# A change to a kernel

A Trainium2 kernel in Tile for eight cores. Each change is traced through the code before it is run; then its result is given, and at the end why.

## The inputs

From the reference program:

~~~python
kernel_name = 'mk_xattn_ffn_d1_seqx_r8_830582'
~~~

The reference program's inputs, by name, type and shape, before any split over the cores:

~~~text
x: bfloat16 [128, 64, 128]
ctx_1024: bfloat16 [128, 64, 128]
L0_xattn_Wq: bfloat16 [128, 128]
L0_xattn_bq: bfloat16 [128]
L0_xattn_Wk: bfloat16 [128, 128]
L0_xattn_bk: bfloat16 [128]
L0_xattn_Wv: bfloat16 [128, 128]
L0_xattn_bv: bfloat16 [128]
L0_xattn_Wo: bfloat16 [128, 128]
L0_xattn_bo: bfloat16 [128]
L0_ffn_weight: bfloat16 [128, 128]
L0_ffn_bias: bfloat16 [128]
L0_ffn_so_conv_w: bfloat16 [32, 4]
L0_ffn_so_conv_b: bfloat16 [32]
L0_ffn_so_gamma: bfloat16 [32]
L0_ffn_so_beta: bfloat16 [32]
L0_ffn_so_lin_w: bfloat16 [128, 32]
L0_ffn_so_lin_b: bfloat16 [128]
L0_ffn_si_conv_w: bfloat16 [32, 4]
L0_ffn_si_conv_b: bfloat16 [32]
L0_ffn_si_gamma: bfloat16 [32]
L0_ffn_si_beta: bfloat16 [32]
L0_ffn_si_lin_w: bfloat16 [128, 32]
L0_ffn_si_lin_b: bfloat16 [128]
~~~

## The kernel

This version passes the check below.

~~~python
import ml_dtypes
import numpy as np
from concourse import mybir
F32 = mybir.dt.float32
BF16 = mybir.dt.bfloat16
ACTF = mybir.ActivationFunctionType
ALU = mybir.AluOpType
AX = mybir.AxisListType
EPS = 1e-5
NEG = -3.0e38
SAFE = 1.0e30
def input_shard_spec():
    return {
        "x": (("core_a", "core_b", "hbm"), None, None),
        "ctx_1024": (("core_a", "core_b", "hbm"), None, None),
    }
def _const_bf16():
    ident = np.eye(128, dtype=np.float32)
    ones_row = np.zeros((128, 128), np.float32)
    ones_row[0] = 1.0
    return np.concatenate([ident, ones_row], axis=1).astype(ml_dtypes.bfloat16)
def _const_f32():
    d = np.arange(128)
    mq = ((d[:, None] // 8) % 4 == np.arange(4)[None, :]).astype(np.float32)
    mb = (d[:, None] // 64 == np.arange(2)[None, :]).astype(np.float32)
    mbr = ((d[:, None] // 32) % 2 == np.arange(2)[None, :]).astype(np.float32)
    m4 = (d[:, None] // 4 == np.arange(32)[None, :]).astype(np.float32)
    return np.concatenate([mq, mb, mbr, m4], axis=1)
def _const_late():
    d = np.arange(128)
    fold = (d[:, None] % 64 == d[None, :] % 64).astype(np.float32) / 16.0
    ident = np.eye(128, dtype=np.float32)
    one = np.ones((128, 128), np.float32)
    epsr = np.tile(np.array([[0.0, EPS / 8.0]], np.float32), (128, 8))
    return np.concatenate([fold, ident, one, epsr], axis=1)
def kernel(tc, ins, outs):
    nc = tc.nc
    x, ctx, out = ins["x"], ins["ctx_1024"], outs[0]
    groups = [list(range(8))]
    d_cb = nc.inline_tensor(_const_bf16(), name="d_cb")
    d_cf = nc.inline_tensor(_const_f32(), name="d_cf")
    d_cl = nc.inline_tensor(_const_late(), name="d_cl")
    PE = nc.tensor
    isq = 1.0 / float(np.sqrt(np.float32(8.0)))
    def row(n):
        return ins[n].rearrange("(o d) -> o d", o=1)
    with (
        tc.sbuf_pool(name="w", bufs=1) as wp,
        tc.sbuf_pool(name="big", bufs=1) as bp,
        tc.sbuf_pool(name="work", bufs=3) as kp,
        tc.psum_pool(name="ps", bufs=2) as pp,
    ):
        x_sb = bp.tile([128, 4, 2, 128], BF16, name="x_sb")
        c_sb = bp.tile([128, 8, 128], BF16, name="c_sb")
        cb = wp.tile([128, 256], BF16, name="cb")
        cf = wp.tile([128, 40], F32, name="cf")
        cl = wp.tile([128, 400], F32, name="cl")
        wq = [wp.tile([128, 128], BF16, name="w_" + n) for n in "qkvo"]
        wff = wp.tile([128, 128], BF16, name="wff")
        lin = wp.tile([128, 2, 2, 32], BF16, name="lin")
        rowsA = wp.tile([3, 128], BF16, name="rowsA")
        rowsB = wp.tile([4, 128], BF16, name="rowsB")
        lrow = wp.tile([1, 512], BF16, name="lrow")
        every = wp.tile([128, 8, 2], F32, name="every")
        gath = bp.tile([128, 3, 8, 256], BF16, name="gath")
        gath3 = bp.tile([64, 2, 8, 256], BF16, name="gath3")
        xv = x.rearrange("(G b) (p tt) d -> G (b p) tt d", G=4, tt=2).rearrange("G p tt d -> p G tt d")
        cv = ctx.rearrange("(T b) k d -> T (b k) d", b=2).rearrange("T p d -> p T d")
        nc.scalar.dma_start(out=cb[:], in_=d_cb[:, :])
        nc.sync.dma_start(out=x_sb[:, 0:2, :, :], in_=xv[:, 0:2, :, :])
        nc.sync.dma_start(out=x_sb[:, 2, :, :], in_=xv[:, 2, :, :])
        nc.sync.dma_start(
            out=x_sb[:, 3, :, :],
            in_=x.rearrange("(G b) s d -> G (b s) d", G=4)[3].rearrange("(tt p) d -> p tt d", tt=2))
        nc.scalar.dma_start(out=c_sb[:, 0:4, :], in_=cv[:, 0:4, :])
        nc.sync.dma_start(out=wq[1][:], in_=ins["L0_xattn_Wk"][:, :])
        nc.sync.dma_start(out=wq[0][:], in_=ins["L0_xattn_Wq"][:, :])
        nc.sync.dma_start(out=cf[:], in_=d_cf[:, :])
        nc.sync.dma_start(out=wq[2][:], in_=ins["L0_xattn_Wv"][:, :])
        g = nc.gpsimd
        for i, n in enumerate(["bq", "bk", "bv"]):
            g.dma_start(out=rowsA[i : i + 1, :], in_=row("L0_xattn_" + n))
        nc.sync.dma_start(out=c_sb[:, 4:8, :], in_=cv[:, 4:8, :])
        nc.sync.dma_start(out=wq[3][:], in_=ins["L0_xattn_Wo"][:, :])
        for i, n in enumerate(["so", "si"]):
            g.dma_start(out=rowsB[0:1, i * 32 : i * 32 + 32], in_=row(f"L0_ffn_{n}_gamma"))
            g.dma_start(out=rowsB[1:2, i * 32 : i * 32 + 32], in_=row(f"L0_ffn_{n}_beta"))
            g.dma_start(out=rowsB[2 + i : 3 + i, :], in_=ins[f"L0_ffn_{n}_conv_w"].rearrange("(o g) f -> o (g f)", o=1))
        nc.sync.dma_start(out=lrow[:, 384:512], in_=row("L0_xattn_bo"))
        nc.sync.dma_start(out=cl[:], in_=d_cl[:, :])
        nc.sync.dma_start(out=wff[:], in_=ins["L0_ffn_weight"][:, :])
        for i, n in enumerate(["so", "si"]):
            nc.sync.dma_start(out=lin[:, 0, i, :], in_=ins[f"L0_ffn_{n}_lin_w"][:, :])
            nc.sync.dma_start(out=lrow[:, i * 128 : i * 128 + 128], in_=row(f"L0_ffn_{n}_lin_b"))
        nc.sync.dma_start(out=lrow[:, 256:384], in_=row("L0_ffn_bias"))
        ident, ones1 = cb[:, 0:128], cb[0:1, 128:256]
        c_mq, c_mb, c_mbr, c_m4 = cf[:, 0:4], cf[:, 4:6], cf[:, 6:8], cf[:, 8:40]
        c_fold, c_idf, c_one1, c_eps = cl[:, 0:128], cl[:, 128:256], cl[0:1, 256:384], cl[0:1, 384:400]
        ET = mybir.EngineType
        with (
            tc.collective(replica_groups=groups, shared_outs=[every[:], gath[:], gath3[:]], sems=6) as cc,
            tc.manual_schedule(engines={ET.PE, ET.DVE, ET.Activation, ET.Pool}),
        ):
            V, A, P = nc.vector, nc.scalar, nc.gpsimd
            A.preload_act_table(ACTF.Sqrt)
            warm = wp.tile([128, 128], BF16, name="warm")
            V.memset(warm[:], 0.0)
            wm_ps = pp.tile([128, 128], F32, name="wm_ps", tag="av")
            def spin(n):
                for _ in range(n):
                    PE.matmul(wm_ps[:], warm[:], warm[:], start=True, stop=True)
            spin(34)
            epsc = wp.tile([128, 1], F32, name="epsc")
            V.memset(epsc[:], EPS)
            onec = wp.tile([128, 1], BF16, name="onec")
            V.memset(onec[:], 1.0)
            half = wp.tile([128, 4], F32, name="half")
            V.memset(half[:], -0.5)
            st1 = bp.tile([128, 8, 6], F32, name="st1")
            mv1 = bp.tile([128, 8, 2], F32, name="mv1")
            rs1 = bp.tile([128, 8], F32, name="rs1")
            ve1 = bp.tile([128, 4], F32, name="ve1")
            xn1 = bp.tile([128, 8, 128], BF16, name="xn1")
            x8 = x_sb[:].rearrange("p a b d -> p (a b) d")
            wT = wp.tile([128, 4, 128], BF16, name="wT")
            ctxT = bp.tile([128, 8, 128], BF16, name="ctxT")
            kT = bp.tile([128, 1024], BF16, name="kT")
            vall = bp.tile([128, 8, 16, 2, 9], BF16, name="vall")
            xnT = bp.tile([128, 8, 128], BF16, name="xnT")
            qT = bp.tile([128, 1024], BF16, name="qT")
            qbd = bp.tile([128, 4, 1024], BF16, name="qbd")
            colsA = wp.tile([128, 3], F32, name="colsA")
            for b2 in range(2):
                P.tensor_copy(
                    vall[:, :, :, b2, 8].rearrange("p a b -> p (a b)"), c_mb[:, b2 : b2 + 1].broadcast_to([128, 128]))
            def stats1(r):
                for i in r:
                    V.bn_stats(st1[:, i, :], x8[:, i, :])
            def aggr1(r):
                for i in r:
                    V.bn_aggr(mv1[:, i, :], st1[:, i, :])
            def apply1(r):
                for i in r:
                    V.tensor_scalar(xn1[:, i, :], x8[:, i, :], mv1[:, i, 0:1], rs1[:, i : i + 1], ALU.subtract, ALU.mult)
            def wtr(i):
                t = pp.tile([128, 128], BF16, name="wT_ps", tag="mm")
                PE.transpose(t[:], wq[i][:], ident)
                return lambda f=A.copy: f(wT[:, i, :], t[:])
            def ctx_tr(hf):
                t = pp.tile([128, 4, 128], BF16, name="t_ps", tag="mm")
                for i in range(4):
                    PE.transpose(t[:, i, :], c_sb[:, hf * 4 + i, :], ident)
                d = ctxT[:, hf * 4 : hf * 4 + 4, :]
                return (lambda: A.copy(d, t[:])) if hf == 0 else (lambda: V.tensor_copy(d, t[:]))
            def x_tr(hf):
                t = pp.tile([128, 4, 128], BF16, name="xt_ps", tag="mm")
                for i in range(4):
                    PE.transpose(t[:, i, :], xn1[:, hf * 4 + i, :], ident)
                return lambda: V.tensor_copy(xnT[:, hf * 4 : hf * 4 + 4, :], t[:])
            def k_proj(hf):
                t = pp.tile([128, 512], F32, name="k_ps", **({"tag": "sc", "bufs": 3} if hf == 0 else {"tag": "mm"}))
                PE.matmul(t[:], wT[:, 1, :], ctxT[:, hf * 4 : hf * 4 + 4, :], start=True, stop=True)
                return lambda: A.activation(kT[:, hf * 512 : hf * 512 + 512], t[:], ACTF.Identity, bias=colsA[:, 1:2])
            def v_proj(hf):
                t = pp.tile([128, 4, 128], F32, name="v_ps", tag="mm")
                for i in range(4):
                    PE.matmul(t[:, i, :], ctxT[:, hf * 4 + i, :], wT[:, 2, :], start=True, stop=True)
                src = t[:].rearrange("p t (h e) -> p t h e", e=8)
                d = vall[:, hf * 4 : hf * 4 + 4, :, :, :]
                return (
                    lambda: A.activation(d[:, :, :, 0, 0:8], src, ACTF.Copy, scale=c_mb[:, 0:1]),
                    (lambda: V.tensor_scalar(d[:, :, :, 1, 0:8], src, c_mb[:, 1:2], None, ALU.mult)) if hf == 0 else
                    (lambda: A.activation(d[:, :, :, 1, 0:8], src, ACTF.Copy, scale=c_mb[:, 1:2])),
                )
            def q_proj(G, n):
                t = pp.tile([128, 256 * n], F32, name="q_ps", **({"tag": "sc", "bufs": 3} if G < 2 else {"tag": "mm"}))
                for i in range(n):
                    src = xnT[:, (G + i) * 2 : (G + i) * 2 + 2, :]
                    PE.matmul(
                        t[:, i * 256 : i * 256 + 256], wT[:, 0, :],
                        src if G + i == 3 else src.rearrange("d t p -> d p t"), start=True, stop=True)
                cs = slice(G * 256, (G + n) * 256)
                def ev():
                    if G == 0:
                        V.tensor_scalar(qT[:, cs], t[:], colsA[:, 0:1], None, ALU.add)
                    else:
                        A.activation(qT[:, cs], t[:], ACTF.Identity, bias=colsA[:, 0:1])
                def mask():
                    for j in range(4):
                        V.tensor_scalar(qbd[:, j, cs], qT[:, cs], c_mq[:, j : j + 1], None, ALU.mult)
                return ev, mask
            oT = bp.tile([128, 4, 256], BF16, name="oT")
            rl4 = bp.tile([128, 4, 32], F32, name="rl4")
            chk = bp.tile([128, 4, 32], BF16, name="chk")
            flag = wp.tile([1, 1], mybir.dt.int32, name="flag")
            xb = bp.tile([128, 4, 2, 128], F32, name="xb")
            x1 = bp.tile([128, 4, 2, 128], F32, name="x1")
            fx = bp.tile([128, 4, 2, 2, 128], BF16, name="fx")
            xn2T = bp.tile([128, 4, 2, 128], BF16, name="xn2T")
            xc_ps = pp.tile([128, 512], F32, name="xc_ps", tag="xc", bufs=1)
            bst = bp.tile([128, 2, 6], F32, name="bst")
            cmat = wp.tile([128, 2, 32], BF16, name="cmat")
            S = {}
            def scores(G, pair):
                for gq in pair:
                    S["sc", G, gq] = pp.tile([128, 512], F32, name="sc", tag="sc", bufs=3)
                for T2 in range(2):
                    for gq in pair:
                        for b2 in range(2):
                            c0 = G * 256 + T2 * 128 + b2 * 64
                            pr = slice(gq * 32, gq * 32 + 32)
                            PE.matmul(
                                S["sc", G, gq][b2 * 64 : b2 * 64 + 64, T2 * 256 : T2 * 256 + 256],
                                kT[pr, c0 : c0 + 64], qbd[pr, :, c0 : c0 + 64],
                                start=True, stop=True, tile_position=(gq * 32, b2 * 64))
            def ex(G, gq):
                pt = kp.tile([128, 2, 4, 64], BF16, name="pt", tag="pt", bufs=6)
                A.activation(pt[:].rearrange("p b c d -> p (b c d)"), S["sc", G, gq][:], ACTF.Exp, scale=isq)
                S["pt", G, gq] = pt
            def avmm(G, pair):
                if pair == QA:
                    S["av", G] = pp.tile([128, 2, 2, 8, 9], F32, name="av", tag="av")
                for T2 in range(2):
                    for j in range(4):
                        for gq in pair:
                            h2, hp = gq // 2, (gq % 2) * 4 + j
                            PE.matmul(
                                S["av", G][h2 * 64 : h2 * 64 + 64, T2, :, hp, :], S["pt", G, gq][:, T2, j, :],
                                vall[:, G * 2 + T2, gq * 4 + j, :, :], start=True, stop=True,
                                tile_position=(0, h2 * 64))
            QA, QB = (0, 2), (1, 3)
            def norm_o(G):
                rl = rl4[:, G, :]
                o = kp.tile([128, 2, 2, 8, 8], BF16, name="o", tag="o")
                avv = S["av", G][:].rearrange("p a b c e -> p (a b c) e")
                V.reciprocal(rl, avv[:, :, 8])
                V.tensor_tensor(
                    o[:].rearrange("p a b c e -> p (a b c) e"), avv[:, :, 0:8],
                    rl.unsqueeze(2).broadcast_to([128, 32, 8]), ALU.mult)
                V.tensor_tensor(chk[:, G, :], rl, avv[:, :, 8], ALU.add)
                S["o", G] = o
            def otr(G):
                oT_ps = pp.tile([128, 256], F32, name="oT_ps", tag="mm")
                for T2 in range(2):
                    for b2 in range(2):
                        for h2 in range(2):
                            c0 = T2 * 128 + b2 * 64
                            PE.matmul(
                                oT_ps[h2 * 64 : h2 * 64 + 64, c0 : c0 + 64],
                                S["o", G][:, T2, b2, :, :].rearrange("p a b -> p (a b)"),
                                ident[:, h2 * 64 : h2 * 64 + 64], start=True, stop=True, tile_position=(0, h2 * 64))
                return lambda: A.copy(oT[:, G, :], oT_ps[:])
            def wo(G):
                t = pp.tile([128, 2, 128], F32, name="wo_ps", tag="mm")
                for tt in range(2):
                    src = oT[:, G, tt * 128 : tt * 128 + 128] if G == 3 else (
                        oT[:, G, :].rearrange("p (a b) -> p a b", b=2)[:, :, tt])
                    PE.matmul(t[:, tt, :], src, wT[:, 3, :], start=True, stop=True)
                return lambda: V.tensor_tensor(x1[:, G, :, :], t[:], xb[:, G, :, :], ALU.add)
            def ln2a(G):
                st = kp.tile([128, 2, 6], F32, name="st2", tag="st2")
                mv = kp.tile([128, 2, 2], F32, name="mv2", tag="mv2")
                ve = kp.tile([128, 2], F32, name="ve2", tag="ve2")
                rs = kp.tile([128, 2], F32, name="rs2", tag="rs2")
                for i in range(2):
                    V.bn_stats(st[:, i, :], x1[:, G, i, :])
                for i in range(2):
                    V.bn_aggr(mv[:, i, :], st[:, i, :])
                V.tensor_scalar(ve[:], mv[:, :, 1], EPS, None, ALU.add)
                P.tensor_tensor(rs[:], ve[:], half[:, 0:2], ALU.pow)
                S["ln2", G] = mv, rs
            def ln2b(G):
                mv, rs = S["ln2", G]
                for i in range(2):
                    V.tensor_scalar(
                        fx[:, G, i, 1, :], x1[:, G, i, :], mv[:, i, 0:1], rs[:, i : i + 1], ALU.subtract, ALU.mult)
            def x2tr(G):
                t = pp.tile([128, 2, 128], BF16, name="x2t_ps", tag="mm")
                for tt in range(2):
                    PE.transpose(t[:, tt, :], fx[:, G, tt, 1, :], ident)
                return lambda: A.copy(xn2T[:, G, :, :], t[:])
            def conv(G):
                hf = G // 2
                hs = slice(hf * 64, hf * 64 + 64)
                cs = slice((G % 2) * 256, (G % 2) * 256 + 256)
                PE.matmul(
                    xc_ps[hs, cs], cmat[:].rearrange("p a b -> p (a b)"),
                    xn2T[:, G, :, :].rearrange("p a b -> p (a b)"), start=True, stop=True, tile_position=(0, hf * 64))
                return lambda: V.bn_stats(bst[hs, G % 2, :], xc_ps[hs, cs])
            stats1(range(0, 4))
            aggr1(range(0, 4))
            A.activation(rs1[:, 0:4], mv1[:, 0:4, 1], ACTF.Sqrt, bias=epsc[:])
            ev_c0 = ctx_tr(0)
            ev_c0()
            stats1(range(4, 6))
            V.reciprocal(rs1[:, 0:4], rs1[:, 0:4])
            e1 = wtr(1)
            e1()
            e0 = wtr(0)
            e0()
            spin(4)
            apply1(range(0, 4))
            stats1(range(6, 8))
            aggr1(range(4, 8))
            A.activation(rs1[:, 4:8], mv1[:, 4:8, 1], ACTF.Sqrt, bias=epsc[:])
            ev_k0 = k_proj(0)
            ev_x0 = x_tr(0)
            ca_ps = pp.tile([128, 3], BF16, name="ca_ps", tag="av")
            PE.transpose(ca_ps[:], rowsA[:], ident[0:3, 0:3])
            ev_x0()
            V.tensor_copy(colsA[:], ca_ps[:])
            ev_k0()
            A.preload_act_table(ACTF.Exp)
            e2 = wtr(2)
            e2(V.tensor_copy)
            spin(6)
            ev_q0, mask0 = q_proj(0, 1)
            ev_q1, mask1 = q_proj(1, 1)
            ev_q0()
            ev_q1()
            mask0()
            va, vb = v_proj(0)
            spin(8)
            e3 = wtr(3)
            e3(V.tensor_copy)
            scores(0, QA)
            ex(0, 0)
            va()
            spin(6)
            scores(0, (1,))
            mask1()
            ev_c1 = ctx_tr(1)
            spin(6)
            V.reciprocal(rs1[:, 4:8], rs1[:, 4:8])
            apply1(range(4, 8))
            ex(0, 2)
            vb()
            ex(0, 1)
            scores(0, (3,))
            spin(4)
            ev_x1 = x_tr(1)
            ev_x1()
            ev_c1()
            bvb = wp.tile([128, 128], BF16, name="bvb")
            P.tensor_copy(bvb[:], colsA[:, 2:3].broadcast_to([128, 128]))
            avmm(0, QA)
            scores(1, QA)
            bo_ps = pp.tile([128, 128], F32, name="bo_ps", tag="mm")
            PE.matmul(bo_ps[:], ones1, lrow[:, 384:512], start=True, stop=False)
            PE.matmul(bo_ps[:], bvb[:], wT[:, 3, :], start=False, stop=True)
            bo2 = wp.tile([128, 128], F32, name="bo2")
            V.tensor_copy(bo2[:], bo_ps[:])
            for G in range(4):
                P.tensor_tensor(
                    xb[:, G, :, :], x_sb[:, G, :, :], bo2[:].unsqueeze(1).broadcast_to([128, 2, 128]), ALU.add)
                if G == 1:
                    P.tensor_copy(rowsB[0:2, 64:128], rowsB[0:2, 0:64])
            ex(0, 3)
            ev_q2, mask2 = q_proj(2, 2)
            avmm(0, QB)
            ex(1, 0)
            scores(1, QB)
            norm_o(0)
            ex(1, 2)
            ev_q2()
            mask2()
            ev_k1 = k_proj(1)
            ex(1, 1)
            avmm(1, QA)
            ev_k1()
            ot = otr(0)
            ex(1, 3)
            va, vb = v_proj(1)
            ot()
            scores(2, QA)
            x1e = wo(0)
            colsB = wp.tile([128, 4], F32, name="colsB")
            x2e = None
            for W in range(2, 5):
                avmm(W - 1, QB)
                if W == 4:
                    norm_o(3)
                x1e()
                ln2a(W - 2)
                if W < 4:
                    ex(W, 0)
                    scores(W, QB)
                if W == 2:
                    va()
                    vb()
                if x2e:
                    x2e()
                    cv = conv(W - 3)
                if W < 4:
                    ex(W, 2)
                    norm_o(W - 1)
                    avmm(W, QA)
                    ex(W, 1)
                if W < 3:
                    scores(W + 1, QA)
                if W < 4:
                    ex(W, 3)
                ot = otr(W - 1)
                ot()
                if x2e:
                    cv()
                else:
                    cb_ps = pp.tile([128, 4], BF16, name="cb_ps", tag="mm")
                    PE.transpose(cb_ps[:], rowsB[:], ident[0:4, 0:4])
                    V.tensor_copy(colsB[:], cb_ps[:])
                ln2b(W - 2)
                x1e = wo(W - 1)
                spin(2)
                x2e = x2tr(W - 2)
                if W == 2:
                    for br in range(2):
                        V.tensor_scalar(cmat[:, br, :], c_m4, colsB[:, 2 + br : 3 + br], None, ALU.mult)
            ck_ps = pp.tile([1, 128], F32, name="ck_ps", tag="av")
            PE.matmul(ck_ps[:], onec[:], chk[:].rearrange("p a b -> p (a b)"), start=True, stop=True)
            cks = wp.tile([1, 1], F32, name="cks")
            V.tensor_reduce(cks[:], ck_ps[:], axis=AX.X, op=ALU.add)
            V.tensor_scalar(flag[:], cks[:], SAFE, None, ALU.is_le)
            safe = nc.values_load(flag[:], engines=[ET.PE, ET.DVE, ET.Activation, ET.Pool], min_val=0, max_val=1)
            x1e()
            ln2a(3)
            x2e()
            cv = conv(2)
            cv()
            ln2b(3)
            x2e = x2tr(3)
            x2e()
            cv = conv(3)
            cv()
            with tc.If(safe == 0, preferred_fallthrough_block=False):
                for G in range(4):
                    for gq in range(4):
                        pr = slice(gq * 32, gq * 32 + 32)
                        s_t = pp.tile([128, 8, 64], F32, name="s_t", tag="sc", bufs=3)
                        for T2 in range(2):
                            for b2 in range(2):
                                c0 = G * 256 + T2 * 128 + b2 * 64
                                for j in range(4):
                                    PE.matmul(
                                        s_t[b2 * 64 : b2 * 64 + 64, T2 * 4 + j, :], qbd[pr, j, c0 : c0 + 64],
                                        kT[pr, c0 : c0 + 64], start=True, stop=True, tile_position=(gq * 32, b2 * 64))
                        rm = kp.tile([128, 8], F32, name="rm", tag="rm")
                        V.tensor_reduce(rm[:], s_t[:], axis=AX.X, op=ALU.max)
                        sd = kp.tile([128, 8, 64], F32, name="sd", tag="sd", bufs=2)
                        V.tensor_tensor(sd[:], s_t[:], rm[:].unsqueeze(2).broadcast_to([128, 8, 64]), ALU.subtract)
                        se = kp.tile([128, 8, 64], BF16, name="se", tag="se", bufs=2)
                        A.activation(se[:], sd[:], ACTF.Exp, scale=isq)
                        e_ps = pp.tile([128, 8, 64], F32, name="e_ps", tag="sc", bufs=3)
                        for i in range(8):
                            for b2 in range(2):
                                PE.matmul(
                                    e_ps[b2 * 64 : b2 * 64 + 64, i, :], se[:, i, :], ident[:, b2 * 64 : b2 * 64 + 64],
                                    start=True, stop=True, tile_position=(0, b2 * 64))
                        pt = kp.tile([128, 2, 4, 64], BF16, name="pt", tag="pt", bufs=6)
                        V.tensor_copy(pt[:].rearrange("p a b c -> p (a b) c"), e_ps[:])
                        S["pt", G, gq] = pt
                    avmm(G, QA)
                    avmm(G, QB)
                    norm_o(G)
                    otr(G)()
                    wo(G)()
                    ln2a(G)
                    ln2b(G)
                    x2tr(G)()
                    conv(G)()
            bmv = kp.tile([128, 2], F32, name="bmv", tag="bmv")
            V.bn_aggr(bmv[:], bst[:].rearrange("p a b -> p (a b)"))
            pay = wp.tile([128, 2], F32, name="pay")
            A.mul(pay[:, 0:1], bmv[:, 0:1], -1.0)
            V.scalar_tensor_tensor(pay[:, 1:2], bmv[:, 0:1], bmv[:, 0:1], bmv[:, 1:2], ALU.mult, ALU.add)
            inc = cc.remote_dma_broadcast_einops(every[:], pay[:], remote_sem=cc.sems[5], repeat="R p f -> S p R f")
            cc.wait_inc(cc.sems[5], inc, acquire=[every[:]])
            A.preload_act_table(ACTF.Gelu)
            P.tensor_copy(lin[:, 1, :, :], lin[:, 0, :, :])
            lt_ps = pp.tile([128, 128], BF16, name="lt_ps", tag="mm")
            PE.transpose(lt_ps[:], lin[:].rearrange("c a b g -> c (a b g)"), ident)
            LIN = wp.tile([128, 2, 128], BF16, name="LIN")
            for br in range(2):
                V.tensor_scalar(LIN[:, br, :], lt_ps[:], c_mbr[:, br : br + 1], None, ALU.mult)
            def full(G):
                fu_ps = pp.tile([128, 2, 128], F32, name="fu_ps", tag="sc", bufs=3)
                for tt in range(2):
                    PE.matmul(fu_ps[:, tt, :], xn2T[:, G, tt, :], wff[:], start=True, stop=True)
                (V.tensor_copy if G == 0 else A.copy)(fx[:, G, :, 0, :], fu_ps[:])
            for G in range(3):
                full(G)
            s_ps = pp.tile([128, 8, 2], F32, name="s_ps", tag="av")
            s2 = s_ps[:].rearrange("p a b -> p (a b)")
            PE.matmul(s2, c_one1, c_eps, start=True, stop=False)
            PE.matmul(s2, c_fold, every[:].rearrange("p a b -> p (a b)"), start=False, stop=True)
            full(3)
            sm = kp.tile([128, 2], F32, name="sm", tag="sm")
            V.tensor_reduce(sm[:], s_ps[:].rearrange("p r s -> p s r"), axis=AX.X, op=ALU.add)
            vv = kp.tile([128, 1], F32, name="vv", tag="vv")
            V.scalar_tensor_tensor(vv[:], sm[:, 0:1], sm[:, 0:1], sm[:, 1:2], ALU.mult, ALU.subtract)
            V.tensor_scalar(vv[:], vv[:], -1.0, EPS, ALU.mult, ALU.max)
            rstd = kp.tile([128, 1], F32, name="rstd", tag="rstd")
            P.tensor_tensor(rstd[:], vv[:], half[:, 0:1], ALU.pow)
            scl = kp.tile([128, 1], F32, name="scl", tag="scl")
            V.tensor_tensor(scl[:], rstd[:], colsB[:, 0:1], ALU.mult)
            shf = kp.tile([128, 1], F32, name="shf", tag="shf")
            V.scalar_tensor_tensor(shf[:], scl[:], sm[:, 0:1], colsB[:, 1:2], ALU.mult, ALU.add)
            xa = bp.tile([128, 512], BF16, name="xa")
            for cs in (slice(0, 128), slice(128, 512)):
                A.activation(xa[:, cs], xc_ps[:, cs], ACTF.Gelu, bias=shf[:], scale=scl[:])
            y = bp.tile([128, 3, 2, 128], BF16, name="y")
            y3 = bp.tile([64, 2, 256], BF16, name="y3")
            ov = out.rearrange("(R G b) (p t) d -> G (b p) R (t d)", R=8, G=4, t=2)
            ov3 = out.rearrange("(R G b) s d -> G R (b s) d", R=8, G=4)[3].rearrange(
                "R (tt p par) d -> tt p R (par d)", tt=2, par=2)
            lgs = bp.tile([128, 8, 2, 128], F32, name="lgs")
            mx = bp.tile([128, 8, 2, 32], F32, name="mx")
            nm = bp.tile([128, 8, 2], F32, name="nm")
            ll = bp.tile([128, 8, 2], F32, name="ll")
            rl = bp.tile([128, 8, 2], F32, name="rl8")
            T = {}
            def logits(t):
                hf = t // 4
                c0 = (t % 4) * 128
                lg = pp.tile([128, 256], F32, name="lg", tag="sc", bufs=3)
                PE.matmul(lg[:], ones1, lrow[:, 0:256], start=True, stop=False)
                PE.matmul(
                    lg[:], xa[hf * 64 : hf * 64 + 64, c0 : c0 + 128],
                    LIN[hf * 64 : hf * 64 + 64, :, :].rearrange("p a b -> p (a b)"),
                    start=False, stop=True, tile_position=(hf * 64, 0))
                d = lgs[:, t, :, :].rearrange("p a b -> p (a b)")
                return (lambda: V.tensor_copy(d, lg[:])) if t == 0 else (lambda: A.copy(d, lg[:]))
            def vmax(t, r):
                for br in (1, 0):
                    V.max(mx[:, t, br, r * 8 : r * 8 + 8], lgs[:, t, br, :] if r == 0 else T["wk", t, br][:])
            def vrep(t, r):
                for br in (1, 0):
                    if r == 0:
                        T["wk", t, br] = kp.tile([128, 128], F32, name="wk", tag="wk", bufs=4)
                    wk = T["wk", t, br]
                    V.match_replace(
                        wk[:], mx[:, t, br, r * 8 : r * 8 + 8], lgs[:, t, br, :] if r == 0 else wk[:], NEG)
            def exps(t):
                A.mul(nm[:, t, :], mx[:, t, :, 0], -1.0)
                e = kp.tile([128, 2, 128], F32, name="e", tag="e")
                for br in (1, 0):
                    A.activation(
                        e[:, br, :], lgs[:, t, br, :], ACTF.Exp, bias=nm[:, t, br : br + 1],
                        accum_out=ll[:, t, br : br + 1])
                T["e", t] = e
            def efm(t):
                ef = kp.tile([128, 2, 128], F32, name="ef", tag="ef")
                P.tensor_tensor(ef[:], T["e", t][:], fx[:, t // 2, t % 2, :, :], ALU.mult)
                T["ef", t] = ef
            def diag(t):
                dg = kp.tile([128, 2, 128], BF16, name="dg", tag="dg")
                for br in (1, 0):
                    A.mul(dg[:, br, :], ident, rl[:, t, br : br + 1])
                T["dg", t] = dg
            def gate_pool(t):
                gm = kp.tile([128, 2, 128], BF16, name="gm", tag="gm")
                mk = kp.tile([128, 2, 128], F32, name="mk", tag="mk")
                for br in (1, 0):
                    P.tensor_scalar(mk[:, br, :], lgs[:, t, br, :], mx[:, t, br, 31:32], None, ALU.is_ge)
                if t == 6:
                    efm(7)
                P.tensor_tensor(gm[:], mk[:], T["ef", t][:], ALU.mult)
                T["gm", t] = gm
            def gate_dve(t, br):
                if br == 1:
                    T["gm", t] = kp.tile([128, 2, 128], BF16, name="gm", tag="gm")
                V.scalar_tensor_tensor(
                    T["gm", t][:, br, :], lgs[:, t, br, :], mx[:, t, br, 31:32], T["ef", t][:, br, :],
                    ALU.is_ge, ALU.mult)
            def fin(t):
                G, tt = t // 2, t % 2
                gm, dg = T["gm", t], T["dg", t]
                last = G == 3
                y_ps = pp.tile([64, 2, 128] if last else [128, 1, 128], F32, name="y_ps", tag="mm")
                xt_ps = pp.tile([128, 128], F32, name="xst_ps", tag="av")
                def acc(lhsT, rhs, start=False, stop=False):
                    for par in range(2 if last else 1):
                        w = lhsT.rearrange("p (a b) -> p a b", b=2)[:, :, par] if last else lhsT
                        PE.matmul(y_ps[:, par, :], w, rhs, start=start, stop=stop and (par == 1 or not last))
                if last:
                    for par in range(2):
                        sl = lambda m: m.rearrange("p (a b) -> p a b", b=2)[:, :, par]
                        PE.matmul(y_ps[:, par, :], sl(c_idf), x1[:, G, tt, :], start=par == 0, stop=False)
                        PE.matmul(y_ps[:, par, :], sl(ones1), lrow[:, 256:384], start=False, stop=False)
                else:
                    acc(c_idf, x1[:, G, tt, :], start=True)
                    acc(ones1, lrow[:, 256:384])
                PE.matmul(xt_ps[:], gm[:, 1, :], dg[:, 1, :], start=True, stop=True)
                xsT = kp.tile([128, 128], BF16, name="xsT", tag="xsT")
                A.copy(xsT[:], xt_ps[:])
                if last:
                    acc(xsT[:], wff[:])
                    if t == 7:
                        vmax7so()
                    acc(dg[:, 0, :], gm[:, 0, :], stop=True)
                    return lambda: A.copy(y3[:, tt, :].rearrange("p (a b) -> p a b", a=2), y_ps[:])
                acc(dg[:, 0, :], gm[:, 0, :])
                acc(xsT[:], wff[:], stop=True)
                return lambda: A.copy(y[:, G, tt, :], y_ps[:, 0, :])
            def send(G):
                inc = cc.remote_dma_broadcast_einops(
                    gath[:, G, :, :], y[:, G, :, :].rearrange("p a b -> p (a b)"), remote_sem=cc.sems[G],
                    repeat="R p f -> S p R f")
                cc.wait_inc(cc.sems[G], inc, acquire=[gath[:, G, :, :]])
                nc.sync.dma_start(out=ov[G], in_=gath[:, G, :, :])
            def send3(tt):
                inc = cc.remote_dma_broadcast_einops(
                    gath3[:, tt, :, :], y3[:, tt, :], remote_sem=cc.sems[3 + tt], repeat="R p f -> S p R f")
                cc.wait_inc(cc.sems[3 + tt], inc, acquire=[gath3[:, tt, :, :]])
                nc.sync.dma_start(out=ov3[tt], in_=gath3[:, tt, :, :])
            cp0 = logits(0)
            cp0()
            cp1 = logits(1)
            cp1()
            A.preload_act_table(ACTF.Exp)
            for t in range(8):
                vmax(t, 0)
                exps(t)
                vrep(t, 0)
                vmax(t, 1)
                if t + 2 < 8:
                    logits(t + 2)()
                if t > 0:
                    gate_pool(t - 1)
                    yev = fin(t - 1)
                if t < 7:
                    efm(t)
                vrep(t, 1)
                vmax(t, 2)
                vrep(t, 2)
                V.reciprocal(rl[:, t, :], ll[:, t, :])
                diag(t)
                if t > 0:
                    yev()
                    if t == 7:
                        send3(0)
                    elif t % 2 == 0:
                        send(t // 2 - 1)
                if t < 7:
                    vmax(t, 3)
            V.max(mx[:, 7, 1, 24:32], T["wk", 7, 1][:])
            gate_dve(7, 1)
            def vmax7so():
                V.max(mx[:, 7, 0, 24:32], T["wk", 7, 0][:])
                gate_dve(7, 0)
            fin(7)()
            send3(1)
~~~

## The check

Each version is built for the chip and then run in the instruction-level simulator with its race detector on. The run must end, and the outputs must be finite and agree with the reference within bounds. A version can fail by a data race, a semaphore race, a deadlock, NaN or inf, wrong values, a read of memory that it has not written, or a refusal by the build. The simulator fills memory that was never written with NaN and refuses most reads of bytes that still belong to an earlier tile. Tile gives a tile its slot at its first write; tiles of one tag take their slots in the order in which the code first writes them, while other ready work may be reordered; a deadlock over slots is found when the kernel is built.

## Change 1, to the kernel above

~~~diff
--- before.py
+++ after.py
@@ -185,12 +185,15 @@
                         V.tensor_scalar(qT[:, cs], t[:], colsA[:, 0:1], None, ALU.add)
                     else:
                         A.activation(qT[:, cs], t[:], ACTF.Identity, bias=colsA[:, 0:1])
-                def mask():
-                    for j in range(4):
-                        V.tensor_scalar(qbd[:, j, cs], qT[:, cs], c_mq[:, j : j + 1], None, ALU.mult)
+                def mask(eng, js, g):
+                    gs = slice(g * 256, g * 256 + 256)
+                    for j in js:
+                        eng.tensor_scalar(qbd[:, j, gs], qT[:, gs], c_mq[:, j : j + 1], None, ALU.mult)
                 return ev, mask
             oT = bp.tile([128, 4, 256], BF16, name="oT")
             rl4 = bp.tile([128, 4, 32], F32, name="rl4")
+            mv2 = bp.tile([128, 4, 2, 2], F32, name="mv2")
+            rs2 = bp.tile([128, 4, 2], F32, name="rs2")
             chk = bp.tile([128, 4, 32], BF16, name="chk")
             flag = wp.tile([1, 1], mybir.dt.int32, name="flag")
             xb = bp.tile([128, 4, 2, 128], F32, name="xb")
@@ -259,18 +262,17 @@
                 return lambda: V.tensor_tensor(x1[:, G, :, :], t[:], xb[:, G, :, :], ALU.add)
             def ln2a(G):
                 st = kp.tile([128, 2, 6], F32, name="st2", tag="st2")
-                mv = kp.tile([128, 2, 2], F32, name="mv2", tag="mv2")
+                mv = mv2[:, G, :, :]
                 ve = kp.tile([128, 2], F32, name="ve2", tag="ve2")
-                rs = kp.tile([128, 2], F32, name="rs2", tag="rs2")
+                rs = rs2[:, G, :]
                 for i in range(2):
                     V.bn_stats(st[:, i, :], x1[:, G, i, :])
                 for i in range(2):
                     V.bn_aggr(mv[:, i, :], st[:, i, :])
                 V.tensor_scalar(ve[:], mv[:, :, 1], EPS, None, ALU.add)
-                P.tensor_tensor(rs[:], ve[:], half[:, 0:2], ALU.pow)
-                S["ln2", G] = mv, rs
+                P.tensor_tensor(rs, ve[:], half[:, 0:2], ALU.pow)
             def ln2b(G):
-                mv, rs = S["ln2", G]
+                mv, rs = mv2[:, G, :, :], rs2[:, G, :]
                 for i in range(2):
                     V.tensor_scalar(
                         fx[:, G, i, 1, :], x1[:, G, i, :], mv[:, i, 0:1], rs[:, i : i + 1], ALU.subtract, ALU.mult)
@@ -318,7 +320,7 @@
             ev_q1, mask1 = q_proj(1, 1)
             ev_q0()
             ev_q1()
-            mask0()
+            mask0(V, range(4), 0)
             va, vb = v_proj(0)
             spin(8)
             e3 = wtr(3)
@@ -326,111 +328,122 @@
             scores(0, QA)
             ex(0, 0)
             va()
-            spin(6)
             scores(0, (1,))
-            mask1()
-            ev_c1 = ctx_tr(1)
-            spin(6)
             V.reciprocal(rs1[:, 4:8], rs1[:, 4:8])
             apply1(range(4, 8))
+            mask1(V, range(4), 1)
+            spin(6)
+            ev_x1 = x_tr(1)
             ex(0, 2)
+            scores(0, (3,))
+            ev_c1 = ctx_tr(1)
+            ev_x1()
             vb()
             ex(0, 1)
-            scores(0, (3,))
-            spin(4)
-            ev_x1 = x_tr(1)
-            ev_x1()
+            ev_q2, mask2 = q_proj(2, 2)
             ev_c1()
+            scores(1, (0,))
+            ev_q2()
+            ex(0, 3)
+            scores(1, (2,))
+            avmm(0, QA)
+            mask2(V, range(4), 2)
             bvb = wp.tile([128, 128], BF16, name="bvb")
             P.tensor_copy(bvb[:], colsA[:, 2:3].broadcast_to([128, 128]))
-            avmm(0, QA)
-            scores(1, QA)
+            mask2(P, (0, 1), 3)
+            ev_k1 = k_proj(1)
+            ex(1, 0)
+            scores(1, (1,))
+            avmm(0, QB)
+            ev_k1()
+            norm_o(0)
+            ex(1, 2)
+            scores(1, (3,))
+            va, vb = v_proj(1)
+            avmm(1, QA)
             bo_ps = pp.tile([128, 128], F32, name="bo_ps", tag="mm")
             PE.matmul(bo_ps[:], ones1, lrow[:, 384:512], start=True, stop=False)
             PE.matmul(bo_ps[:], bvb[:], wT[:, 3, :], start=False, stop=True)
             bo2 = wp.tile([128, 128], F32, name="bo2")
             V.tensor_copy(bo2[:], bo_ps[:])
+            ex(1, 1)
+            scores(2, (0,))
+            va()
+            vb()
+            mask2(V, (2, 3), 3)
             for G in range(4):
                 P.tensor_tensor(
                     xb[:, G, :, :], x_sb[:, G, :, :], bo2[:].unsqueeze(1).broadcast_to([128, 2, 128]), ALU.add)
-                if G == 1:
+                if G == 0:
                     P.tensor_copy(rowsB[0:2, 64:128], rowsB[0:2, 0:64])
-            ex(0, 3)
-            ev_q2, mask2 = q_proj(2, 2)
-            avmm(0, QB)
-            ex(1, 0)
-            scores(1, QB)
-            norm_o(0)
-            ex(1, 2)
-            ev_q2()
-            mask2()
-            ev_k1 = k_proj(1)
-            ex(1, 1)
-            avmm(1, QA)
-            ev_k1()
             ot = otr(0)
             ex(1, 3)
-            va, vb = v_proj(1)
+            scores(2, (2,))
+            avmm(1, QB)
             ot()
-            scores(2, QA)
+            ex(2, 0)
+            scores(2, (1,))
+            norm_o(1)
             x1e = wo(0)
+            x1e()
+            ln2a(0)
+            ex(2, 2)
+            scores(2, (3,))
+            avmm(2, QA)
+            ot = otr(1)
+            ex(2, 1)
+            scores(3, (0,))
+            ot()
+            cb_ps = pp.tile([128, 4], BF16, name="cb_ps", tag="mm")
+            PE.transpose(cb_ps[:], rowsB[:], ident[0:4, 0:4])
             colsB = wp.tile([128, 4], F32, name="colsB")
-            x2e = None
-            for W in range(2, 5):
-                avmm(W - 1, QB)
-                if W == 4:
-                    norm_o(3)
-                x1e()
-                ln2a(W - 2)
-                if W < 4:
-                    ex(W, 0)
-                    scores(W, QB)
-                if W == 2:
-                    va()
-                    vb()
-                if x2e:
-                    x2e()
-                    cv = conv(W - 3)
-                if W < 4:
-                    ex(W, 2)
-                    norm_o(W - 1)
-                    avmm(W, QA)
-                    ex(W, 1)
-                if W < 3:
-                    scores(W + 1, QA)
-                if W < 4:
-                    ex(W, 3)
-                ot = otr(W - 1)
-                ot()
-                if x2e:
-                    cv()
-                else:
-                    cb_ps = pp.tile([128, 4], BF16, name="cb_ps", tag="mm")
-                    PE.transpose(cb_ps[:], rowsB[:], ident[0:4, 0:4])
-                    V.tensor_copy(colsB[:], cb_ps[:])
-                ln2b(W - 2)
-                x1e = wo(W - 1)
-                spin(2)
-                x2e = x2tr(W - 2)
-                if W == 2:
-                    for br in range(2):
-                        V.tensor_scalar(cmat[:, br, :], c_m4, colsB[:, 2 + br : 3 + br], None, ALU.mult)
+            V.tensor_copy(colsB[:], cb_ps[:])
+            ex(2, 3)
+            scores(3, (2,))
+            ln2b(0)
+            avmm(2, QB)
+            x1e = wo(1)
+            ex(3, 0)
+            scores(3, (1,))
+            norm_o(2)
+            x1e()
+            ln2a(1)
+            for br in range(2):
+                V.tensor_scalar(cmat[:, br, :], c_m4, colsB[:, 2 + br : 3 + br], None, ALU.mult)
+            ex(3, 2)
+            scores(3, (3,))
+            x2e = x2tr(0)
+            avmm(3, QA)
+            ot = otr(2)
+            ex(3, 1)
+            x2e()
+            ot()
+            ln2b(1)
+            ex(3, 3)
+            cv = conv(0)
+            cv()
+            avmm(3, QB)
+            norm_o(3)
+            x1e = wo(2)
+            x1e()
+            spin(4)
+            x2e = x2tr(1)
+            x2e()
+            ot = otr(3)
             ck_ps = pp.tile([1, 128], F32, name="ck_ps", tag="av")
             PE.matmul(ck_ps[:], onec[:], chk[:].rearrange("p a b -> p (a b)"), start=True, stop=True)
+            ot()
+            ln2a(2)
+            cv = conv(1)
             cks = wp.tile([1, 1], F32, name="cks")
             V.tensor_reduce(cks[:], ck_ps[:], axis=AX.X, op=ALU.add)
             V.tensor_scalar(flag[:], cks[:], SAFE, None, ALU.is_le)
-            safe = nc.values_load(flag[:], engines=[ET.PE, ET.DVE, ET.Activation, ET.Pool], min_val=0, max_val=1)
+            spin(4)
+            x1e = wo(3)
             x1e()
             ln2a(3)
-            x2e()
-            cv = conv(2)
             cv()
-            ln2b(3)
-            x2e = x2tr(3)
-            x2e()
-            cv = conv(3)
-            cv()
+            safe = nc.values_load(flag[:], engines=[ET.PE, ET.DVE, ET.Activation, ET.Pool], min_val=0, max_val=1)
             with tc.If(safe == 0, preferred_fallthrough_block=False):
                 for G in range(4):
                     for gq in range(4):
@@ -464,9 +477,21 @@
                     otr(G)()
                     wo(G)()
                     ln2a(G)
-                    ln2b(G)
-                    x2tr(G)()
-                    conv(G)()
+                    if G < 2:
+                        ln2b(G)
+                        x2tr(G)()
+                        conv(G)()
+            ln2b(2)
+            spin(2)
+            x2e = x2tr(2)
+            x2e()
+            ln2b(3)
+            cv = conv(2)
+            x2e = x2tr(3)
+            x2e()
+            cv()
+            cv = conv(3)
+            cv()
             bmv = kp.tile([128, 2], F32, name="bmv", tag="bmv")
             V.bn_aggr(bmv[:], bst[:].rearrange("p a b -> p (a b)"))
             pay = wp.tile([128, 2], F32, name="pay")
~~~

### Trace

Step 1. The hunks in order.
- `mask` becomes `mask(eng, js, g)`, writing `qbd[:, j, gs]` one 256-column group at a time, on V or P.
- `mv2` [128,4,2,2] and `rs2` [128,4,2] become persistent `bp` tiles; the `kp` tags of those names and `S["ln2", G]` go.
- The attention section is reordered: new order of first writes on PSUM tag `mm` (2), new places for those on `sc` (3), `av` (2) and SBUF tag `pt` (6). The loop over `W` is unrolled.
- `values_load` moves after `ln2a(3)` and `cv()`.
- In the `If`, `ln2b`, `x2tr` and `conv` run for `G < 2` only; groups 2 and 3 run after the `If`, with a new `spin(2)`.

Step 2. Does every group of `qbd` get written before it is read? `mask0(V, range(4), 0)` writes columns 0:256 and `mask1(V, range(4), 1)` writes 256:512. `mask2(V, range(4), 2)` writes 512:768. For 768:1024, `mask2(P, (0, 1), 3)` writes j=0,1 and `mask2(V, (2, 3), 3)` writes j=2,3. The parameter `g` shadows the outer queue handle only inside the function. `qT[:, 512:1024]` comes from `ev_q2()`, above all three mask2 calls. The first reader of group 3 is `scores(3, (0,))`, far below. The Pool form has SBUF operands only (`qT` bf16, `c_mq` an fp32 [128,1]); the Trainium skill's PSUM page bars GpSimd from PSUM alone, and no PSUM is touched here. Coverage is complete.

Step 3. `kT` and `vall`. `scores(1, ..)` reads columns 256:512, from `ev_k0`. `scores(2, (0,))` reads 512 on, and `ev_k1()` stands above it. `k_proj(1)` reads `ctxT[:, 4:8]`, written by `ev_c1()` earlier. `avmm(0)` and `avmm(1)` read `vall` tiles 0..3, filled by the first `va()` and `vb()`; both precede `avmm(0, QA)`. `avmm(2, QA)` reads tiles 4,5, and the second `va(); vb()` precede it. `q_proj(2, 2)` reads `xnT[:, 4:8]`, written by `ev_x1()` before it.

Step 4. Tag `sc`, three slots. k0, q0, q1 are tiles 1..3, evacuated early. Scores (0,0),(0,2),(0,1) are 4,5,6. (0,3) is 7 and needs 4, read by `ex(0, 0)`. (1,0) is 8 and needs 5, read by `ex(0, 2)` above. (1,2) is 9 and needs 6, `ex(0, 1)` above. (1,1) is 10 and needs 7, `ex(0, 3)` above. (1,3) is 11 and needs 8, `ex(1, 0)` above. Middle trip: (2,1) is 14 and needs 11, `ex(1, 3)` above. Last: (3,3) is 19 and needs 16, the tile of (2,0)... corrected in the next step.

Step 5. Counting again: (2,0)=12, (2,2)=13, (2,1)=14, (2,3)=15, (3,0)=16, (3,2)=17, (3,1)=18, (3,3)=19. Tile 19 needs 16, which is (3,0), read by `ex(3, 0)` above `scores(3, (3,))`. The order holds throughout.

Step 6. Tag `mm`, two slots. v_proj(0) is 6, wtr(3) is 7 (evacuated by `e3`), x_tr(1) is 8 and takes 7's slot. Then `ev_c1 = ctx_tr(1)` is tile 9, and it stands above both `ev_x1()` and `vb()`, while tiles 6 and 8 are still to be read. Is that a cycle? PE stops at the first transpose of tile 9 until one of the two slots is released. `ev_x1` is on V; before it V has `rs1` reciprocal, `apply1`, `mask1` and earlier work. `rs1` comes from an early ACT Sqrt, `mask1` needs `ev_q1` on ACT, and `ev_x1` needs the four transposes of x_tr(1), which PE issues before tile 9. Nothing on V up to `ev_x1` needs a PE instruction at or after tile 9. ACT's `ex(0, 2)` needs scores (0,2), also earlier on PE. So `ev_x1` runs, tile 8 is released, and PE goes on: a stall, not a cycle, provided each engine keeps its own order. The printed lines do not show how `manual_schedule` treats engines against each other; they name an engine set.

Step 7. Rest of `mm`: q_proj(2,2) is 10 with 9 live, and `vb()` above it has freed 6. k_proj(1) is 11 after `ev_c1` and `ev_q2`. v_proj(1) is 12, live until `va(); vb()`; bo_ps is 13, in 11's slot, read by the `bo2` copy. otr(0) is 14, `ot()`, wo(0) 15, `x1e()`, otr(1) 16, cb_ps 17, wo(1) 18, `x1e()`. x2tr(0) is 19, then otr(2) is 20 with 19 live and 18 released. `x2e(); ot()` free both. wo(2), x2tr(1), otr(3), wo(3) each follow evacuations. No second out-of-order write appears.

Step 8. Tag `av`. `wm_ps` now holds one slot past the `If`, because of `spin(2)` below it. The other slot serves av(0..3), ck_ps and the four in the `If` in turn. `norm_o(0)` stands above `avmm(1, QA)`, `norm_o(1)` above `avmm(2, QA)`, `norm_o(2)` above `avmm(3, QA)`, `norm_o(3)` above ck_ps. ck_ps is read by `V.tensor_reduce(cks[:]..` before the `If`; in the `If`, `norm_o(G)` precedes the next `avmm`. `s_ps` and `xst_ps` come after the last spin. One slot suffices.

Step 9. Tag `pt`, six slots. The 7th, ex(1,1), needs (0,0), read by `avmm(0, QA)` above. The 11th, ex(2,1), needs (1,0), read by `avmm(1, QA)` above. The 13th, ex(3,0), needs (1,1), `avmm(1, QB)` above. The 16th, ex(3,3), needs (2,2), `avmm(2, QA)` above. Tag `o` has three: o(3) needs o(0), read by `otr(0)` long before.

Step 10. LayerNorm and conv. Is `mv2[:, G]` or `rs2[:, G]` read before its write? `ln2a(0)` precedes `ln2b(0)`, `ln2a(1)` precedes `ln2b(1)`; `ln2a(2)` and `ln2a(3)` precede the `If`, and `ln2b(2)`, `ln2b(3)` follow it. If the fallback runs, `ln2a(G)` rewrites all four, and groups 2 and 3 are normalised afterwards from the new `x1`. Shapes: `mv[:, i, :]` is [128,2], `rs[:, i : i + 1]` is [128,1]. `cmat` is written above `conv(0)`; `colsB` above `cmat`; `rowsB[0:2, 64:128]` is copied at `G == 0`, above the `cb_ps` transpose. `xn2T[:, 1]` is written by the `x2e()` above `conv(1)`.

Step 11. `xc_ps` in one bank: conv(1)'s `cv()` runs after `wo(3)`, and no line rebinds `cv` between. After the `If`, conv(2) writes partitions 64:128, columns 0:256, and conv(3) columns 256:512. Each is one `start=True` matmul, so the zero region of the PSUM page costs only bits, and data of the other columns stays. `bst` gets all four entries before `bn_aggr`. PE writes against V reads of that bank fall under Tile's bank-level dependencies.

Step 12. `chk` has all four groups before `ck_ps`: `norm_o(3)` stands above it. `flag` is written by V before `values_load`. Pool order: `bvb`, group-3 masks, `xb`, then the pow of `ln2a`; each waits on something issued earlier. The collective part is untouched. The new SBUF tiles take under 100 bytes a partition.

Step 13. Weighing. The riskiest new access is the first write of ctx_tr(1)'s tile with both `mm` slots still to be read; it is closed by `ev_x1()`, which depends only on earlier PE work. A residual risk is a builder that refuses that order. All other buffers are written before they are read, with matching groups. The forecast is a pass.

Verdict before the run: it passes the check (chance of passing: 80 in 100).

### Result

The version deadlocked.

~~~text
concourse.bass_interp.DeadlockException: Deadlock detected!
Tile av_943 (needed by I-774, BassTileConditionalBlock from kernel.py::447) is waiting for a slot of tag 'av' (without tag= or offset=, a tile's tag is its name) of pool 'ps' (bufs=2); only 1 of that tag's slots is held (by wm_ps_159), but this control-flow block can't start until as many are free as its body uses.
If the tiles on a line above must be live at the same time, raise bufs= for their tag or give some of them another tag.
Core 0, ins I-1699, InstTensorScalarPtr from kernel.py::277 deadlocked waiting for instruction I-1463, InstTensorTensor from kernel.py::262 to complete in instruction I-1699
Core 0, ins I-1699, InstTensorScalarPtr from kernel.py::277 deadlocked waiting for instruction I-1471, InstTensorTensor from kernel.py::273 to complete in instruction I-1699
Core 0, ins I-1699, InstTensorScalarPtr from kernel.py::277 deadlocked waiting for instruction I-1468, InstBNStatsAggregate from kernel.py::271 to complete in instruction I-1699
Core 0, ins I-1699, InstTensorScalarPtr from kernel.py::277 deadlocked waiting for instruction I-774, BassTileConditionalBlock from kernel.py::447 to start in instruction I-1699
Core 0, ins I-1700, InstTensorScalarPtr from kernel.py::277 deadlocked waiting for instruction I-1463, InstTensorTensor from kernel.py::262 to complete in instruction I-1700
Core 0, ins I-1700, InstTensorScalarPtr from kernel.py::277 deadlocked waiting for instruction I-1469, InstBNStatsAggregate from kernel.py::271 to complete in instruction I-1700
Core 0, ins I-1700, InstTensorScalarPtr from kernel.py::277 deadlocked waiting for instruction I-1471, InstTensorTensor from kernel.py::273 to complete in instruction I-1700
Core 0, ins I-1700, InstTensorScalarPtr from kernel.py::277 deadlocked waiting for instruction I-1699, InstTensorScalarPtr from kernel.py::277 to start in instruction I-1700
[cut]
~~~

## Trying a fix

The message says that the conditional block, `kernel.py::447`, cannot start: its body wants more `av` slots free than there are, and the only held one belongs to `wm_ps_159`. Tag `av` has two slots. The body first writes four `av` tiles, one per `avmm(G, QA)`, so it claims both. `wm_ps` stays live because the change put `spin(2)` below the `If`, between `ln2b(2)` and `x2tr(2)`. That use waits behind the block, and the block waits for the slot. Step 8's "One slot suffices" counts turns inside the body, not what its start asks for. I-1699 and I-1700, at line 277, are likely the `ln2b` pair behind the block. The list is cut. A repair can end the old tile's life above the `If`. Giving the late `spin(2)` a fresh `av` tile does so and keeps the warming matmuls.

~~~diff
--- before.py
+++ after.py
@@ -483,4 +483,5 @@
                         conv(G)()
             ln2b(2)
+            wm_ps = pp.tile([128, 128], F32, name="wm_ps2", tag="av")
             spin(2)
             x2e = x2tr(2)
~~~

`spin` reads `wm_ps` when called, so the old tile's last use becomes `spin(4)` above `wo(3)`, and `ck_ps` is read before the block: both `av` slots are free. The new tile is first written after the block and its last use precedes `s_ps`, with no added PSUM. Tags `mm`, `sc` and `pt` have no tile live across the `If`. The remaining risk is a fault in the reordered attention that the build error hid; the recount finds none. Chance of passing: 88 in 100.

The patched version passed the check.

The pass confirms that `wm_ps`, live across the `If`, was the fault, and that no slot fault or wrong value was hidden behind it in the check; the patched version was not run on a chip. The patch cures the fault for the check and gives up nothing of the change: `spin(2)` stays between `ln2b(2)` and `x2tr(2)`. Moving that spin above the `If` would also end the tile's life in time, but would change where the change put it.

## Why change 1 failed

The deciding rule comes from the message: a control-flow block starts only when as many slots of a tag are free as its body uses for the tiles that it first writes. Tile keeps a slot until its tile's last access, and the `with tc.manual_schedule(...)` region appears to keep PE's written order, so the spin could not run ahead of the block. Before the change every `spin` stood above the `If`, and `ck_ps` was read there too, so both `av` slots were free.

On a chip. The build stops while the instructions are being ordered, so no program exists and nothing reaches a chip.

The trace in hindsight. Step 8 went wrong. It saw the fact that mattered, "`wm_ps` now holds one slot past the `If`, because of `spin(2)` below it", then closed with "One slot suffices". That assumed that the body draws `av` slots one after another, as straight-line code does. Setting the body's whole demand, both slots of `bufs=2`, against the one slot held from before to after the block would have shown the shortage.

Step 6 spent its suspicion on tag `mm` and Step 13 kept the residual risk there; the printed part of the message names no `mm` tile, and the patched version passes with the `mm` order unchanged. Step 12's "under 100 bytes" holds for the new tiles: `mv2` is 64 bytes and `rs2` 32 a partition, 96 in all. Step 4's last line names (2,0) as tile 16 of tag `sc`; it is (3,0), as Step 5 puts right, and the slip played no part in the failure.

To carry over. When a change adds a use of an old tile after a Tile conditional block, check whether that tile now holds a slot across the block, and count all the slots of its tag that the block's body uses for the tiles that it first writes as needed free before the block starts.
